# Two-channel group normalisation, hexagonal five-tap convolutions and a residual add

A Trainium2 kernel in raw Bass, and a series of changes to it. Each change is traced through the code, then its result is given.

The kernel handles 2048 images as 64 chunks; a chunk puts two images' 64 channels on 128 partitions and holds 16 such pairs. SP loads chunks into eight slots of `xs`, the vector engine computes statistics over neighbouring channel pairs, and the vector and scalar engines share the normalisation into one of two padded buffers `tn`. GPSIMD wraps the borders, TensorE accumulates five taps per rectangle into four PSUM banks per buffer, the scalar engine copies the banks to `res` with the bias, and GPSIMD adds them into `xs` for SP to store. At the start `tn[1]` holds the raw weights, whose used taps are gathered, transposed by matmuls against `ident` and copied to `wts`. Explicit semaphores order all the engines and transfers.

## The inputs

The reference program's inputs, by name, type and shape:

~~~text
x: float32 [2048, 64, 16, 16]
L0_conv_w_up: float32 [64, 64, 4, 4]
L0_conv_b_up: float32 [64]
L0_conv_w_left: float32 [64, 64, 4, 4]
L0_conv_b_left: float32 [64]
L0_conv_w_right: float32 [64, 64, 4, 4]
L0_conv_b_right: float32 [64]
~~~

## The kernel

This version passes the check below.

~~~python
from contextlib import ExitStack
import concourse.bass as bass
import numpy as np
from concourse import mybir
F32 = mybir.dt.float32
F16 = mybir.dt.float16
ALU = mybir.AluOpType
ACT = mybir.ActivationFunctionType
AX = mybir.AxisListType
P = 128
B, C, HW = 2048, 64, 16
PIX = HW * HW
G = 16
NCHUNK = B // (2 * G)
SLOTS = 8
LAG = 2
GD = 8
GD0 = 10
EPS = 1e-5
GROUP = 2 * PIX
TP = 18
T_PAIR = 17 * TP
def t_at(r, c):
    return TP * (r - 1) + c
UP, LEFT, RIGHT = range(3)
TAPS = [
    [(0, 0), (0, 1), (1, 1), (2, 1), (2, 2)],
    [(1, 1), (2, 0), (2, 1), (2, 2), (3, 1)],
    [(1, 1), (2, 1), (2, 2), (2, 3), (3, 3)],
]
OUT_AT = [(0, 0), (1, 0), (1, 1)]
NT = 5
NTAP = 3 * NT
BANKS = [
    [(UP, 2, 0, 3, 2, 1, 6), (UP, 3, 0, 2, 2, 1, 6)],
    [(LEFT, 2, 0, 2, 2, 1, 6), (LEFT, 3, 1, 2, 2, 1, 6), (LEFT, 1, 1, 2, 5, 2, 4)],
    [(RIGHT, 3, 0, 2, 2, 1, 6), (RIGHT, 2, 0, 1, 2, 1, 6), (RIGHT, 1, 0, 2, 5, 3, 4)],
    [(RIGHT, 4, 1, 1, 2, 1, 7), (RIGHT, 0, 1, 2, 7, 3, 2), (UP, 1, 1, 2, 6, 3, 3), (LEFT, 0, 1, 2, 7, 4, 2)],
]
CROSSED = (False, True, False, True)
NB = len(BANKS)
BANK_COLS = [sum(r[3] * r[6] for r in rects) * G for rects in BANKS]
BANK_AT = [sum(BANK_COLS[:j]) for j in range(NB)]
QUARTER = G // 4
WRAPS = [
    (t_at(1, 3), t_at(13, 15), [(13 * TP + 13, -11 * TP - 11, 2), (TP - 1, TP - 1, 4)]),
    (t_at(1, 5), t_at(13, 5), [(13 * TP, -11 * TP, 2), (TP + 2, TP + 2, 4)]),
    (t_at(6, 0), t_at(6, 12), [(13, -11, 2), (2 * TP + 1, 2 * TP + 1, 4)]),
    (t_at(4, 1), t_at(16, 13), [(10 * TP + 5, -14 * TP - 7, 2), (9, -3, 2)]),
    (t_at(7, 13), t_at(7, 1), [(4 * TP + 2, 4 * TP + 2, 2)]),
]
PREP_BANKS = 2 * NB
W_AT = ((0, 0), (C, 0), (0, 1))
STAT_OPS = 9
def view(tensor, at, dims, first=0, parts=P):
    full = tensor[:, ]
    row = full.ap[0][0]
    return bass.AP(full.tensor, full.offset + first * row + at, [[row, parts]] + [list(d) for d in dims])
def hex_conv(nc, x, w_up, b_up, w_left, b_left, w_right, b_right, out):
    ctx = ExitStack()
    with ctx:
        def sb(name, shape, dt):
            return ctx.enter_context(nc.sbuf_tensor(name, shape, dt))
        def sem(name):
            return ctx.enter_context(nc.semaphore(name))
        x_dram = x.rearrange("(n g h) c r q -> n (h c) g (r q)", g=G, h=2)
        out_dram = out.rearrange("(n g h) c r q -> n (h c) g (r q)", g=G, h=2)
        xs = sb("xs", [P, SLOTS, G * PIX], F32)
        tn = [sb(f"tn{b}", [P, G * T_PAIR], F32) for b in range(2)]
        wts = sb("wts", [P, NTAP, C], F32)
        res = sb("res", [P, sum(BANK_COLS)], F32)
        ident = sb("ident", [P, C], F32)
        blank = sb("blank", [P, P], F16)
        bias = sb("bias", [P, 3], F32)
        stats = sb("stats", [P, 2, G, 3], F32)
        mate = sb("mate", [P, G, 3], F32)
        gap = sb("gap", [P, G], F32)
        gap2 = sb("gap2", [P, G], F32)
        msum = sb("msum", [P, G], F32)
        m2 = sb("m2", [P, G], F32)
        var = sb("var", [P, G], F32)
        std = sb("std", [P, G], F32)
        warm = sb("warm", [C, 1], F32)
        small = sb("small", [P, 3, G], F32)
        rstd = sb("rstd", [P, G], F32)
        nmr = sb("nmr", [P, G], F32)
        psum = [ctx.enter_context(nc.psum_tensor(f"bank{j}", [P, 512], F32)) for j in range(2 * NB)]
        def w_raw(t):
            at = C * 16 * W_AT[t][1]
            return tn[1][W_AT[t][0]:W_AT[t][0] + C, at:at + C * 16]
        def w_used(t, n):
            at = 2 * C * 16 + C * (NT * W_AT[t][1] + n)
            return tn[1][W_AT[t][0]:W_AT[t][0] + C, at:at + C]
        loaded = [sem(f"loaded{s}") for s in range(SLOTS)]
        stored = [sem(f"stored{s}") for s in range(SLOTS)]
        w_loaded = [sem(f"w_loaded{t}") for t in range(3)]
        b_loaded = sem("b_loaded")
        quarter = [sem(f"quarter{n}") for n in range(3)]
        cleared = sem("cleared")
        identity = sem("identity")
        edges_clear = sem("edges_clear")
        taps_used = [sem(f"taps_used{t}") for t in range(3)]
        bn_done = sem("bn_done")
        stat_step = sem("stat_step")
        var_ready = sem("var_ready")
        std_ready = sem("std_ready")
        norm_ready = sem("norm_ready")
        t_dve = sem("t_dve")
        t_act = sem("t_act")
        t_ready = sem("t_ready")
        turned = [sem(f"turned{t}") for t in range(3)]
        bank_full = [sem(f"bank_full{j}") for j in range(NB)]
        bank_empty = sem("bank_empty")
        bank_added = sem("bank_added")
        def t_image(b, g):
            return view(tn[b], g * T_PAIR + t_at(1, 1), [(TP, HW), (1, HW)])
        def wait_t_free(engine, k):
            if k == 0:
                engine.wait_ge(cleared, 3)
            elif k == 1:
                engine.wait_ge(edges_clear, 1)
            else:
                for j in (2, 3):
                    engine.wait_ge(bank_full[j], 2 * (k - 1))
        def x_image(s, g):
            return xs[:, s, g * PIX:(g + 1) * PIX].rearrange("p (r q) -> p r q", q=HW)
        def gather_taps(t):
            raw = w_raw(t).rearrange("p (c k) -> p c k", k=16)
            for n, (a, b) in enumerate(TAPS[t]):
                last = nc.scalar.copy(w_used(t, n), raw[:, :, 4 * a + b])
            return last
        block = ctx.enter_context(nc.Block())
        @block.sync
        def _(sp):
            def load(k):
                s = k % SLOTS
                sp.dma_start(xs[:, s, :].rearrange("p (g q) -> p g q", g=G), x_dram[k]).then_inc(loaded[s], 16)
            def store(k):
                s = k % SLOTS
                sp.wait_ge(bank_added, NB * (k + 1))
                sp.dma_start(out_dram[k], xs[:, s, :].rearrange("p (g q) -> p g q", g=G)).then_inc(stored[s], 16)
            for n in range(4):
                pairs = slice(QUARTER * n, QUARTER * (n + 1))
                sp.dma_start(xs[:, 0, :].rearrange("p (g q) -> p g q", g=G)[:, pairs],
                             x_dram[0][:, pairs]).then_inc(quarter[n] if n < 3 else loaded[0], 16)
            for t, w in enumerate((w_up, w_left, w_right)):
                sp.dma_start(w_raw(t), w.rearrange("o c a b -> o (c a b)")).then_inc(w_loaded[t], 16)
            load(1)
            load(2)
            for t, b in enumerate((b_up, b_left, b_right)):
                for h in range(2):
                    sp.dma_start(bias[C * h:C * h + C, t:t + 1],
                                 b.rearrange("(o a) -> o a", a=1)).then_inc(b_loaded, 16)
            for k in range(3, SLOTS):
                load(k)
            for k in range(NCHUNK - 1):
                store(k)
                if 0 < k < NCHUNK - SLOTS + 1:
                    sp.wait_ge(stored[(k - 1) % SLOTS], 16 * ((k - 1) // SLOTS + 1))
                    load(k + SLOTS - 1)
            for half in range(2):
                pairs = slice(G // 2 * half, G // 2 * (half + 1))
                sp.wait_ge(bank_added, NB * (NCHUNK + half))
                sp.dma_start(out_dram[NCHUNK - 1][:, pairs],
                             xs[:, SLOTS - 1, :].rearrange("p (g q) -> p g q", g=G)[:, pairs]
                             ).then_inc(stored[SLOTS - 1], 16)
            for s in range(SLOTS):
                sp.wait_ge(stored[s], 16 * (NCHUNK // SLOTS + (s == SLOTS - 1)))
        @block.vector
        def _(dve):
            def bn(k, u0, u1):
                if k >= NCHUNK:
                    return
                s = k % SLOTS
                if u0 == 0 and k:
                    dve.wait_ge(loaded[s], 16 * (k // SLOTS + 1))
                for u in range(u0, u1):
                    both = view(xs, (s * G + 2 * u) * PIX, [(1, PIX), (PIX, 2)])
                    last = nc.vector.bn_stats(stats[:, k % 2, 2 * u:2 * u + 2].rearrange("p g a -> p (g a)"), both)
                if u1 == G // 2:
                    last.then_inc(bn_done, 1)
            def moments(k, ahead):
                done = STAT_OPS * k
                own = stats[:, k % 2]
                nc.vector.stream_shuffle(mate[:].rearrange("p g a -> p (g a)"), own.rearrange("p g a -> p (g a)"),
                                         [p ^ 1 for p in range(32)]).then_inc(stat_step, 1)
                bn(ahead, 0, 1)
                dve.wait_ge(stat_step, done + 1)
                nc.vector.tensor_tensor(gap[:], own[:, :, 1], mate[:, :, 1], ALU.subtract).then_inc(stat_step, 1)
                nc.vector.tensor_tensor(m2[:], own[:, :, 2], mate[:, :, 2], ALU.add).then_inc(stat_step, 1)
                nc.vector.tensor_tensor(msum[:], own[:, :, 1], mate[:, :, 1], ALU.add).then_inc(stat_step, 1)
                dve.wait_ge(stat_step, done + 2)
                nc.vector.scalar_tensor_tensor(gap2[:], gap[:], float(PIX // 2), gap[:],
                                               op0=ALU.mult, op1=ALU.mult).then_inc(stat_step, 1)
                bn(ahead, 1, 2)
                dve.wait_ge(stat_step, done + 5)
                nc.vector.scalar_tensor_tensor(var[:], gap2[:], EPS * GROUP, m2[:],
                                               op0=ALU.add, op1=ALU.add).then_inc(var_ready, 1)
                bn(ahead, 2, 4)
            def norms(k, ahead):
                done = STAT_OPS * k + 5
                dve.wait_ge(std_ready, k + 1)
                nc.vector.reciprocal(small[:, 0], std[:]).then_inc(stat_step, 1)
                bn(ahead, 4, 5)
                dve.wait_ge(stat_step, done + 1)
                nc.vector.scalar_tensor_tensor(small[:, 1], var[:], -0.5 / GROUP, small[:, 0],
                                               op0=ALU.mult, op1=ALU.mult).then_inc(stat_step, 1)
                bn(ahead, 5, 6)
                dve.wait_ge(stat_step, done + 2)
                nc.vector.tensor_tensor(small[:, 2], small[:, 1], small[:, 0], ALU.mult).then_inc(stat_step, 1)
                bn(ahead, 6, 7)
                dve.wait_ge(stat_step, done + 3)
                nc.vector.scalar_tensor_tensor(rstd[:], small[:, 2], 1.5, small[:, 0],
                                               op0=ALU.add, op1=ALU.mult).then_inc(stat_step, 1)
                bn(ahead, 7, 8)
                dve.wait_ge(stat_step, done + 4)
                nc.vector.scalar_tensor_tensor(nmr[:], msum[:], -0.5, rstd[:],
                                               op0=ALU.mult, op1=ALU.mult).then_inc(norm_ready, 1)
            def t_pairs(b, s, g0, g1):
                for g in range(g0, g1):
                    last = nc.vector.tensor_scalar(t_image(b, g), x_image(s, g), rstd[:, g:g + 1], nmr[:, g:g + 1],
                                                   ALU.mult, ALU.add)
                return last
            def normalise(k, pairs=GD):
                dve.wait_ge(norm_ready, k + 1)
                wait_t_free(dve, k)
                t_pairs(k % 2, k % SLOTS, 0, pairs).then_inc(t_dve, 1)
            for n in range(4):
                if n < 3:
                    dve.wait_ge(quarter[n], 16)
                else:
                    dve.wait_ge(loaded[0], 16)
                bn(0, QUARTER // 2 * n, QUARTER // 2 * (n + 1))
            dve.wait_ge(bn_done, 1)
            moments(0, NCHUNK)
            norms(0, NCHUNK)
            normalise(0, GD0)
            bn(1, 0, G // 2)
            dve.wait_ge(bn_done, 2)
            for k in range(1, NCHUNK):
                moments(k, k + 1)
                norms(k, k + 1)
                normalise(k)
                if k + 1 < NCHUNK:
                    dve.wait_ge(bn_done, k + 2)
        @block.scalar
        def _(act):
            def root(k):
                act.wait_ge(var_ready, k + 1)
                nc.scalar.activation(std[:], var[:], ACT.Sqrt, scale=1.0 / GROUP).then_inc(std_ready, 1)
            def normalise(k, g0):
                act.wait_ge(norm_ready, k + 1)
                wait_t_free(act, k)
                for g in range(g0, G):
                    last = nc.scalar.activation(t_image(k % 2, g), x_image(k % SLOTS, g), ACT.Identity,
                                                bias=nmr[:, g:g + 1], scale=rstd[:, g:g + 1])
                last.then_inc(t_act, 1)
            def unload_weights(t):
                act.wait_ge(turned[t], 1)
                return nc.scalar.copy(wts[:, NT * t:NT * (t + 1), :],
                                      psum[t][:, 0:NT * C].rearrange("p (n o) -> p n o", o=C))
            def evacuate(k, b, j, pairs=G):
                act.wait_ge(bank_full[j], 2 * (k + 1))
                if k:
                    act.wait_ge(bank_added, NB * (k - 1) + j + 1)
                at = 0
                for n, rect in enumerate(BANKS[j]):
                    if n and rect[0] == BANKS[j][n - 1][0]:
                        continue
                    cols = sum(q[3] * q[6] * pairs for q in BANKS[j][n:] if q[0] == rect[0])
                    for to, frm in (((0, C), (C, 0)) if CROSSED[j] else ((None, None),)):
                        onto = slice(0, P) if to is None else slice(to, to + C)
                        banks = slice(0, P) if to is None else slice(frm, frm + C)
                        last = nc.scalar.activation(res[onto, BANK_AT[j] + at:BANK_AT[j] + at + cols],
                                                    psum[NB * b + j][banks, at:at + cols], ACT.Identity,
                                                    bias=bias[onto, rect[0]:rect[0] + 1])
                    at += cols
                last.then_inc(bank_empty, 1)
            act.wait_ge(identity, 1)
            nc.scalar.activation(warm[:], ident[0:C, 0:1], ACT.Sqrt)
            for t in range(3):
                if t == 2:
                    root(0)
                act.wait_ge(w_loaded[t], 16)
                gather_taps(t).then_inc(taps_used[t], 1)
            normalise(0, GD0)
            for t in range(2):
                unload_weights(t)
            unload_weights(RIGHT).then_inc(bank_empty, PREP_BANKS)
            root(1)
            normalise(1, GD)
            act.wait_ge(b_loaded, 16 * 6)
            for k in range(LAG, NCHUNK):
                root(k)
                for j in range(NB):
                    evacuate(k - LAG, k % 2, j)
                normalise(k, GD)
            for k in range(NCHUNK - LAG, NCHUNK + 1):
                for j in range(NB):
                    evacuate(k, k % 2, j, G if k < NCHUNK - 1 else G // 2)
        @block.gpsimd
        def _(pool):
            nc.gpsimd.memset(blank[:].bitcast(F32), 0.0)
            nc.gpsimd.memset(ident[:], 0.0).then_inc(cleared, 1)
            pool.wait_ge(cleared, 1)
            nc.gpsimd.affine_select(out=ident[:], in_=ident[:], compare_op=ALU.not_equal, fill=1.0,
                                    base=0, pattern=[[-1, C]], channel_multiplier=1).then_inc(cleared, 1)
            pool.wait_ge(cleared, 2)
            nc.gpsimd.affine_select(out=ident[:], in_=ident[:], compare_op=ALU.not_equal, fill=1.0,
                                    base=-C, pattern=[[-1, C]], channel_multiplier=1).then_inc(identity, 1)
            def clear_edges(t):
                nc.gpsimd.memset(view(t, t_at(1, 17), [(T_PAIR, G), (TP, HW), (1, 2)]), 0.0)
                nc.gpsimd.memset(view(t, t_at(1, 0), [(T_PAIR, G), (1, 1)]), 0.0)
                return nc.gpsimd.memset(view(t, t_at(17, 1), [(T_PAIR, G), (1, TP - 1)]), 0.0)
            clear_edges(tn[0]).then_inc(cleared, 1)
            for t in range(3):
                pool.wait_ge(turned[t], 1)
            clear_edges(tn[1]).then_inc(edges_clear, 1)
            def add(k, s, j, g0=0, pairs=G):
                pool.wait_ge(bank_empty, PREP_BANKS + NB * k + j + 1)
                at = BANK_AT[j]
                for t, r0, c0, rows, dr, dc, w in BANKS[j]:
                    x0 = (s * G + g0) * PIX + HW * (2 * r0 + OUT_AT[t][0]) + 2 * c0 + OUT_AT[t][1]
                    xstep = 2 * HW * dr + 2 * dc
                    onto = view(xs, x0, [(PIX, pairs), (xstep, rows), (2, w)])
                    last = nc.gpsimd.tensor_tensor(onto, view(res, at, [(rows * w, pairs), (w, rows), (1, w)]),
                                                   onto, ALU.add)
                    at += rows * w * pairs
                last.then_inc(bank_added, 1)
            def wrap(k):
                b = k % 2
                pool.wait_ge(t_dve, k + 1)
                pool.wait_ge(t_act, k + 1)
                for dst, src, dims in WRAPS:
                    last = nc.gpsimd.tensor_copy(view(tn[b], dst, [(T_PAIR, G)] + [(d, n) for d, _, n in dims]),
                                                 view(tn[b], src, [(T_PAIR, G)] + [(d, n) for _, d, n in dims]))
                last.then_inc(t_ready, 1)
            for k in range(NCHUNK):
                if k >= LAG:
                    for j in range(NB):
                        add(k - LAG, (k - LAG) % SLOTS, j)
                wrap(k)
            for j in range(NB):
                add(NCHUNK - LAG, (NCHUNK - LAG) % SLOTS, j)
            for half in range(2):
                for j in range(NB):
                    add(NCHUNK - 1 + half, SLOTS - 1, j, G // 2 * half, G // 2)
        @block.tensor
        def _(pe):
            pe.wait_ge(identity, 1)
            for t in range(3):
                rows = slice(W_AT[t][0], W_AT[t][0] + C)
                pe.wait_ge(taps_used[t], 1)
                for n in range(NT):
                    for to in (0, C):
                        last = nc.tensor.matmul(psum[t][to:to + C, n * C:(n + 1) * C], w_used(t, n), ident[rows, :],
                                                start=True, stop=True, skip_group_check=True)
                last.then_inc(turned[t], 1)
            pe.wait_ge(bank_empty, PREP_BANKS)
            def taps(b, rect, tap, g0, pairs, first):
                t, r0, c0, rows, dr, dc, w = rect
                r, c = 2 * r0 + tap[0], 2 * c0 + tap[1]
                return view(tn[b], g0 * T_PAIR + t_at(r, c),
                            [(T_PAIR, pairs), (2 * TP * dr + 2 * dc, rows), (2, w)], first, C)
            def bank_taps(b, bank, j, g0, pairs):
                at = 0
                for q, rect in enumerate(BANKS[j]):
                    cols = rect[3] * rect[6] * pairs
                    for n, tap in enumerate(TAPS[rect[0]]):
                        yield cols
                        for first in (0, C):
                            to = C - first if CROSSED[j] else first
                            last = nc.tensor.matmul(
                                psum[bank + j][to:to + C, at:at + cols],
                                wts[first:first + C, NT * rect[0] + n, :],
                                taps(b, rect, tap, g0, pairs, first), start=(q == 0 and n == 0),
                                stop=(n == NT - 1), skip_group_check=True)
                            if q == len(BANKS[j]) - 1 and n == NT - 1:
                                last.then_inc(bank_full[j], 1)
                    at += cols
                yield 0
            def gate(j):
                nc.tensor.matmul(psum[j][:, BANK_COLS[j % NB]:BANK_COLS[j % NB] + 2], blank[:], blank[:, 0:2],
                                 start=True, stop=True, skip_group_check=True)
            def convolve(k, b, bank=None, g0=0, pairs=G):
                bank = NB * (b if bank is None else bank)
                for js in ((0, 1), (2, 3)):
                    pe.wait_ge(bank_empty, NB * k + js[1] + 1)
                    gate(bank + js[0])
                    work = [bank_taps(b, bank, j, g0, pairs) for j in js]
                    spent = [0, 0]
                    cols = [next(w) for w in work]
                    while any(cols):
                        n = min((m for m in range(2) if cols[m]), key=lambda m: spent[m])
                        spent[n] += cols[n]
                        cols[n] = next(work[n])
            with pe.Fori(0, NCHUNK // 2 - 1) as i:
                for b in range(2):
                    pe.wait_ge(t_ready, 2 * i + b + 1)
                    convolve(2 * i + b, b)
            pe.wait_ge(t_ready, NCHUNK - 1)
            convolve(NCHUNK - 2, 0)
            pe.wait_ge(t_ready, NCHUNK)
            for half in range(2):
                convolve(NCHUNK - 1 + half, 1, 1 - half, G // 2 * half, G // 2)
_INS = ["x", "L0_conv_w_up", "L0_conv_b_up", "L0_conv_w_left", "L0_conv_b_left", "L0_conv_w_right", "L0_conv_b_right"]
def kernel(**inputs):
    import concourse.bacc as _bacc
    from concourse.bass_utils import run_bass_kernel_spmd as _run
    nc = _bacc.Bacc("TRN2", target_bir_lowering=False, num_devices=1,
                     dynamic_dma_scratch_size=4096)
    arrays, args = {}, []
    for name in _INS:
        a = np.ascontiguousarray(inputs[name])
        arrays[f"in_{name}"] = a
        args.append(nc.dram_tensor(f"in_{name}", a.shape, mybir.dt.from_np(a.dtype), kind="ExternalInput").ap())
    shape = arrays["in_x"].shape
    out = nc.dram_tensor("out_0", shape, F32, kind="ExternalOutput").ap()
    hex_conv(nc, *args, out)
    r = _run(nc, [arrays], core_ids=[0])
    return r.results[0]["out_0"]
~~~

## The check

Each version is built for the chip and then run in the instruction-level simulator with its race detector on. The run must end, and the outputs must be finite and agree with the reference within bounds. A version can fail by a data race (a PSUM bank conflict among them), a semaphore race, a deadlock, NaN or inf, wrong values, a read of memory that it has not written, or a refusal by the build. The simulator fills memory that was never written with NaN and refuses most reads of bytes that still belong to an earlier tile.

## Change 1, to the kernel above

~~~diff
--- before.py
+++ after.py
@@ -124,10 +124,10 @@
                     engine.wait_ge(bank_full[j], 2 * (k - 1))
         def x_image(s, g):
             return xs[:, s, g * PIX:(g + 1) * PIX].rearrange("p (r q) -> p r q", q=HW)
-        def gather_taps(t):
+        def gather_taps(copy, t):
             raw = w_raw(t).rearrange("p (c k) -> p c k", k=16)
             for n, (a, b) in enumerate(TAPS[t]):
-                last = nc.scalar.copy(w_used(t, n), raw[:, :, 4 * a + b])
+                last = copy(w_used(t, n), raw[:, :, 4 * a + b])
             return last
         block = ctx.enter_context(nc.Block())
         @block.sync
@@ -278,11 +278,9 @@
                 last.then_inc(bank_empty, 1)
             act.wait_ge(identity, 1)
             nc.scalar.activation(warm[:], ident[0:C, 0:1], ACT.Sqrt)
-            for t in range(3):
-                if t == 2:
-                    root(0)
-                act.wait_ge(w_loaded[t], 16)
-                gather_taps(t).then_inc(taps_used[t], 1)
+            root(0)
+            act.wait_ge(w_loaded[RIGHT], 16)
+            gather_taps(nc.scalar.copy, RIGHT).then_inc(taps_used[RIGHT], 1)
             normalise(0, GD0)
             for t in range(2):
                 unload_weights(t)
@@ -313,6 +311,9 @@
                 nc.gpsimd.memset(view(t, t_at(1, 0), [(T_PAIR, G), (1, 1)]), 0.0)
                 return nc.gpsimd.memset(view(t, t_at(17, 1), [(T_PAIR, G), (1, TP - 1)]), 0.0)
             clear_edges(tn[0]).then_inc(cleared, 1)
+            for t in (UP, LEFT):
+                pool.wait_ge(w_loaded[t], 16)
+                gather_taps(nc.gpsimd.tensor_copy, t).then_inc(taps_used[t], 1)
             for t in range(3):
                 pool.wait_ge(turned[t], 1)
             clear_edges(tn[1]).then_inc(edges_clear, 1)
~~~

The change has the GPSIMD engine gather the UP and LEFT taps after clearing the edges of `tn[0]`, and leaves the scalar engine only the RIGHT taps, still after `root(0)`. Two things are to be checked: whether every `w_used` copy is complete before the transposing matmuls read it, and whether the waits on `w_loaded`, `taps_used` and `turned` can all be met in the new order.

`gather_taps(nc.gpsimd.tensor_copy, t).then_inc(taps_used[t], 1)` hangs the increment on the last of five copies over the same 64 partitions. Each Q7 core takes its instructions in strict FIFO order, and PE passes `pe.wait_ge(taps_used[t], 1)` before it reads `w_used(t, n)`. The first place holds.

SP raises `w_loaded` without waiting for anything. RIGHT's gather stands behind `var_ready`, which needs no taps, and Pool waits for `turned` only after its own gathers. There is no circle.

Pool's own order decides. The second `affine_select` reads `ident` on all 128 partitions, with core 4 on 64-79, and raises `identity`, for which Pool never waits; the three memsets add no wait. `W_AT[1]` is `(C, 0)`, so a LEFT copy starts at partition 64 and core 0, which serves the first 16 partitions of every instruction, takes 64-79. By the Trainium skill's "GPSIMD Engine Reference", consecutive Pool instructions are no barrier between cores. Core 0 can therefore read those partitions while core 4 still reads them, and two cores reading the same 16 partitions at once can corrupt data. The copy's write meets core 4's memset writes likewise, but its read comes first.

Verdict: it fails with a data race.

Result: the version failed with a data race.

~~~text
RaceCondition: Serialization hazard (Pool instruction with Q7 core 4 reading SBUF partitions 64-79 then Pool instruction with Q7 core 0 reading SBUF partitions 64-79): the earlier instruction is Pool instruction #9 and engine Pool is only synchronized with Pool instructions through #8 when the current instruction issues; two Q7 cores both reading, or both writing, the same 16 SBUF partitions at the same time can corrupt data and hang the Pool engine (seen on trn2 hardware). Make the Pool engine wait for the earlier instruction's completion before it issues the current one.
Earlier instruction:
[cut]
~~~

## Change 2, to the kernel above

~~~diff
--- before.py
+++ after.py
@@ -124,10 +124,10 @@
                     engine.wait_ge(bank_full[j], 2 * (k - 1))
         def x_image(s, g):
             return xs[:, s, g * PIX:(g + 1) * PIX].rearrange("p (r q) -> p r q", q=HW)
-        def gather_taps(t):
+        def gather_taps(copy, t):
             raw = w_raw(t).rearrange("p (c k) -> p c k", k=16)
             for n, (a, b) in enumerate(TAPS[t]):
-                last = nc.scalar.copy(w_used(t, n), raw[:, :, 4 * a + b])
+                last = copy(w_used(t, n), raw[:, :, 4 * a + b])
             return last
         block = ctx.enter_context(nc.Block())
         @block.sync
@@ -276,13 +276,11 @@
                                                     bias=bias[onto, rect[0]:rect[0] + 1])
                     at += cols
                 last.then_inc(bank_empty, 1)
-            act.wait_ge(identity, 1)
+            act.wait_ge(cleared, 2)
             nc.scalar.activation(warm[:], ident[0:C, 0:1], ACT.Sqrt)
-            for t in range(3):
-                if t == 2:
-                    root(0)
-                act.wait_ge(w_loaded[t], 16)
-                gather_taps(t).then_inc(taps_used[t], 1)
+            root(0)
+            act.wait_ge(w_loaded[RIGHT], 16)
+            gather_taps(nc.scalar.copy, RIGHT).then_inc(taps_used[RIGHT], 1)
             normalise(0, GD0)
             for t in range(2):
                 unload_weights(t)
@@ -313,6 +311,9 @@
                 nc.gpsimd.memset(view(t, t_at(1, 0), [(T_PAIR, G), (1, 1)]), 0.0)
                 return nc.gpsimd.memset(view(t, t_at(17, 1), [(T_PAIR, G), (1, TP - 1)]), 0.0)
             clear_edges(tn[0]).then_inc(cleared, 1)
+            for t in (UP, LEFT):
+                pool.wait_ge(w_loaded[t], 16)
+                gather_taps(nc.gpsimd.tensor_copy, t).then_inc(taps_used[t], 1)
             for t in range(3):
                 pool.wait_ge(turned[t], 1)
             clear_edges(tn[1]).then_inc(edges_clear, 1)
~~~

The change moves the UP and LEFT tap gathers to the GPSIMD engine and makes the scalar engine's warm-up activation wait for `cleared` at 2 instead of `identity`. Two things are to be checked: whether each `taps_used[t]` is raised only after all of its `w_used` copies have landed, and whether no write to `ident` can overlap the warm-up's read of `ident[0:C, 0:1]`.

Each gather makes five copies and hangs `taps_used[t]` on the fifth. UP uses partitions 0-63 and LEFT 64-127, so for one `t` every Q7 core finishes its share in order. RIGHT's five run on the scalar engine's strict FIFO. PE waits for each `taps_used[t]` at 1, so the first place holds.

`cleared` reaches 1 with the memset of `ident` and 2 with the first `affine_select`. The second one has `ident[:]` as both `out` and `in_` and issues behind `pool.wait_ge(cleared, 2)`. The warm-up now issues behind `act.wait_ge(cleared, 2)` and carries no increment. One event releases both, so Pool rewrites `ident` while the scalar engine may be reading `ident[0:C, 0:1]`. On a chip this overlap alters no number: `base=-C` leaves rows 0-63 as they were, and no line reads `warm`.

A second fault follows: LEFT copies put core 0 on partitions 64-79, where core 4 served that `affine_select`, and Pool never waits for `identity`. Those copies stand later in Pool's program, so the race on `ident` is met first.

Verdict: it fails with a data race.

Result: the version failed with a data race.

~~~text
RaceCondition: Single-core race (core 0)
WRITE(ident) without proper synchronization with prior op READ(ident) which is Activation instruction #1, but this WRITE is only synchronized with Activation instructions through #0.
Prior Instruction I-2890 : ACT Activation wait:S[cleared]>=2 out=[dt.float32@warm_set:[[1, 64], [1, 1]]] in=[dt.float32@ident_set:[[64, 64], [1, 1]], 0, 1, 0] func=ActivationFunctionType.Sqrt 
Current Instruction I-4907 :  PL TensorScalarAffineSelect out=[dt.float32@ident_set:[[64, 128], [1, 64]]] in=[R[Pool_val_1065353216_4908], dt.float32@ident_set:[[64, 128], [1, 64]]] base=-64 pattern=[[-1, 64]] channel_multiplier=1 compare_op=AluOpType.not_equal fill_value=nan  update:S[identity]++1
~~~

## Change 3, to the kernel above

~~~diff
--- before.py
+++ after.py
@@ -279,10 +279,9 @@
             act.wait_ge(identity, 1)
             nc.scalar.activation(warm[:], ident[0:C, 0:1], ACT.Sqrt)
             for t in range(3):
-                if t == 2:
-                    root(0)
                 act.wait_ge(w_loaded[t], 16)
                 gather_taps(t).then_inc(taps_used[t], 1)
+            root(0)
             normalise(0, GD0)
             for t in range(2):
                 unload_weights(t)
~~~

The change moves `root(0)` on the scalar engine from before the RIGHT tap gather to after all three gathers. Two things are to be checked: whether no wait ahead of `root(0)` depends on the `std_ready` increment that it makes, and whether `std` is still written between the vector engine's write of `var` and its reciprocal for the first chunk.

Ahead of `root(0)` the scalar engine now waits for `identity` at 1 and for `w_loaded[0]`, `w_loaded[1]` and `w_loaded[2]` at 16. Pool raises `identity` after waiting only for its own `cleared` counts. SP issues the three weight transfers behind the four quarter loads of chunk 0, with no wait before them. None of these sources reads `std_ready`, so all four waits are met and `root(0)` is reached.

`root(0)` still opens with `act.wait_ge(var_ready, k + 1)`, at 1, which the last operation of `moments(0)` raises on completing `var`. Its Sqrt writes `std` and raises `std_ready` to 1. `norms(0)` passes `dve.wait_ge(std_ready, k + 1)` only then, and its reciprocal reads `std`.

The next write of `std` is `root(1)`, behind `var_ready` at 2. `moments(1)` raises that after waiting for `stat_step` at 14, a count that includes chunk 0's reciprocal. The vector engine merely starts `norms(0)` later. The gathers keep their own waits and increments, so `taps_used` reaches 1 three times.

Verdict: it passes the check.

Result: the version passed the check.
